# A change to a kernel

A Trainium2 kernel in Tile. Each change is traced through the code before it is run; then its result is given, and at the end why.

## The inputs

From the reference program:

~~~python
kernel_name = 'mk_gnn_preln_d1_gnn_r8_3d1fe4'
_drawn_inputs = setup_inputs
def setup_inputs(seed: int=0):
    np.random.seed(seed)
    _w = jnp.asarray
    def _rec_inputs():
        import jax
        import jax.numpy as jnp
        _gk = jax.random.key(seed)
        x = -0.0002117 + 1 * jax.random.normal(jax.random.fold_in(_gk, 1), (12500, 256), jnp.float32)
        src = jax.random.randint(jax.random.fold_in(_gk, 2), (200000,), 0, 12500, jnp.int32)
        dst = jax.random.randint(jax.random.fold_in(_gk, 3), (200000,), 0, 12500, jnp.int32)
        _o = jnp.argsort(dst, stable=True)
        src = src[_o]
        dst = dst[_o]
        return (x, src, dst)
    x, src, dst = _rec_inputs()
    def _L0_gnn_setup():
        import jax, jax.numpy as jnp
        import numpy as np
        N = 12500
        D = 256
        E = 37500
        BN_EPS = 1e-05
        def _batchnorm(x, gamma, beta):
            mean = jnp.mean(x, axis=0)
            var = jnp.var(x, axis=0)
            return (x - mean) * jax.lax.rsqrt(var + BN_EPS) * gamma + beta
        key = jax.random.key(seed)
        ks = jax.random.split(key, 8)
        h = jax.random.normal(ks[0], (N, D), dtype=jnp.float32)
        edge_index = jax.random.randint(ks[1], (2, E), 0, N, dtype=jnp.int64)
        W1 = jax.random.normal(ks[2], (D, 2 * D), dtype=jnp.float32) / np.sqrt(D)
        b1 = jnp.zeros((2 * D,), dtype=jnp.float32)
        g1 = jnp.ones((2 * D,), dtype=jnp.float32)
        bt1 = jnp.zeros((2 * D,), dtype=jnp.float32)
        W2 = jax.random.normal(ks[3], (2 * D, D), dtype=jnp.float32) / np.sqrt(2 * D)
        b2 = jnp.zeros((D,), dtype=jnp.float32)
        g2 = jnp.ones((D,), dtype=jnp.float32)
        bt2 = jnp.zeros((D,), dtype=jnp.float32)
        eps_gin = jnp.zeros((), dtype=jnp.float32)
        return {'h': h, 'edge_index': edge_index, 'W1': W1, 'b1': b1, 'g1': g1, 'bt1': bt1, 'W2': W2, 'b2': b2, 'g2': g2, 'bt2': bt2, 'eps_gin': eps_gin}
    _L0_gnn_all = _L0_gnn_setup()
    _L0_gnn_in = {k: v for k, v in _L0_gnn_all.items() if k in ('W1', 'b1', 'g1', 'bt1', 'W2', 'b2', 'g2', 'bt2', 'eps_gin')}
    del _L0_gnn_all
    return {'x': x, 'src': src, 'dst': dst, 'L0_gnn_W1': _L0_gnn_in['W1'], 'L0_gnn_b1': _L0_gnn_in['b1'], 'L0_gnn_g1': _L0_gnn_in['g1'], 'L0_gnn_bt1': _L0_gnn_in['bt1'], 'L0_gnn_W2': _L0_gnn_in['W2'], 'L0_gnn_b2': _L0_gnn_in['b2'], 'L0_gnn_g2': _L0_gnn_in['g2'], 'L0_gnn_bt2': _L0_gnn_in['bt2'], 'L0_gnn_eps_gin': _L0_gnn_in['eps_gin']}
def setup_inputs(seed=0):
    import zlib
    import numpy as np
    out = dict(_drawn_inputs(seed))
    spreads = {'L0_gnn_b1': (0.0, 0.8),
     'L0_gnn_g1': (1.0, 0.2),
     'L0_gnn_bt1': (0.0, 0.302),
     'L0_gnn_b2': (0.0, 0.8),
     'L0_gnn_g2': (1.0, 0.2),
     'L0_gnn_bt2': (0.0, 0.1)}
    factors = {}
    for name, (base, spread) in spreads.items():
        noise = np.random.default_rng([zlib.crc32(name.encode()), seed]).standard_normal(out[name].shape)
        drawn = base * np.exp(spread * noise) if base else spread * noise
        out[name] = jnp.asarray(drawn.astype(out[name].dtype))
    for name, factor in factors.items():
        out[name] = (out[name] * factor).astype(out[name].dtype)
    return out
~~~

## The kernel

This version passes the check below. Parts that the changes do not touch are left out, as marked.

~~~python
import functools
from contextlib import ExitStack
import concourse.bass as bass
import concourse.tile as tile
from concourse import mybir
# ... lines 6 to 11 stand in the diff
PSUM = bass.MemoryType.PSUM
DRAM = bass.MemoryType.DRAM
# ... lines 14 to 28 stand in the diff
CLOSE = 5
@with_exitstack
def kernel_body(
    ctx: ExitStack,
# ... lines 33 to 46 left out
):
    nc = tc.nc
    N, D = x.shape
    E = src.shape[0]
    H = w1.shape[1]
    DC = D // P
    HC = H // P
    CH = P * R
    NCH = -(-N // CH)
    assert N % R == 0 and E // P >= LEAD * GT
    chunks = []
    for g in range(NCH):
        rows = min(CH, N - g * CH)
        chunks.append((g * CH, rows // R))
    NTILE = -(-E // P)
    full_tiles = E // P
    left = E - full_tiles * P
# ... lines 64 to 69 stand in the diff
    consts = ctx.enter_context(tc.tile_pool(name="consts", bufs=1))
    dram = ctx.enter_context(tc.tile_pool(name="dram", bufs=1, space=DRAM))
    h_tab = dram.tile([N, 2 * D], F32, name="h_tab")
    h_one = dram.tile([N, D], F32, name="h_one")
    def move(eng, sb, table, g, store):
        n0, w = chunks[g]
# ... lines 76 to 85 left out
    nc.gpsimd.iota(jp, pattern=[[1, P]], base=0, channel_multiplier=-1)
    ident = consts.tile([P, P], F32, name="ident")
# ... lines 88 to 92 left out
    srcT = consts.tile([P, NBLK * P], I32, name="srcT")
    dstT = consts.tile([P, NBLK * P], F32, name="dstT")
    shift = consts.tile([P, NG], F32, name="shift")
    base = consts.tile([P, NG], F32, name="base")
    flag = consts.tile([1, 1], I32, name="flag")
    col_i = consts.tile([P, WIDE], I32, name="col_i")
    row_i = consts.tile([P, 1], I32, name="row_i")
# ... lines 100 to 106 stand in the diff
    def slots(ga, t, n=1):
        for lo, hi, tile_ in ga:
            if lo <= t < hi:
# ... lines 110 to 129 left out
    at = 0
    for _, n in vec_list:
# ... lines 132 to 134 left out
    with ExitStack() as es:
        raw = es.enter_context(tc.tile_pool(name="raw", bufs=1))
        ps_t = es.enter_context(tc.tile_pool(name="ps_t", bufs=3, space=PSUM))
        ps_v = es.enter_context(tc.tile_pool(name="ps_v", bufs=1, space=PSUM))
        PART = NBLK * P
        whole = E // PART
# ... lines 141 to 154 left out
        at = 0
# ... lines 156 to 193 left out
        first = raw.tile([P, P], F32, name="first")
        nc.gpsimd.memset(first, 0.0)
        nc.gpsimd.memset(first[0:1, :], 1.0)
        pb = ps_v.tile([P, NG], F32, name="pb")
        nc.tensor.matmul(
# ... lines 199 to 204 stand in the diff
        nc.gpsimd.iota(row_i, pattern=[[0, 1]], base=0, channel_multiplier=1)
        for i in range(EARLY):
            for t in reversed(range(GT)):
                k = i * GT + t
                nc.gpsimd.indirect_dma_start(
                    out=slot(early[i], t), out_offset=None, in_=x,
                    in_offset=bass.IndirectOffsetOnAxis(ap=srcF if k == GT - 1 else srcE[:, k : k + 1], axis=0),
                )
        nc.vector.tensor_sub(shift, pb, place)
# ... lines 214 to 229 stand in the diff
            nc.scalar.activation(
                below[:rows, :n], v[:rows, t0 : t0 + n], AF.Relu, bias=zero[:rows], scale=-1.0,
                accum_out=cnt[:rows, 2 * k : 2 * k + 1],
            )
            nc.vector.reduce_max(top[:rows, k : k + 1], v[:rows, t0 : t0 + n], axis=mybir.AxisListType.X)
            nc.vector.tensor_scalar(
# ... lines 236 to 244 stand in the diff
        nc.vector.tensor_scalar(flag, some, 1.0, None, op0=OP.min)
        nc.scalar.copy(vcols, pv)
    st1 = consts.tile([P, HC, NCH, 6], F32, name="st1")
# ... lines 248 to 250 left out
    def merge(st, mv, count, upto):
# ... lines 252 to 254 left out
        both = st[:, :, upto - 1, :].rearrange("p f (k s) -> p f k s", s=3)
# ... lines 256 to 260 left out
    def norm(pool, st, mv, count, gamma, beta, bias, tag, upto=1):
# ... lines 262 to 264 left out
        of = pool.tile([P, count], F32, name="of" + tag)
# ... lines 266 to 276 left out
        sc, of, sd, mean = (t[:, f : f + 1] for t in to)
# ... lines 278 to 294 left out
        nb = ln.tile([P, R], F32, name="nb")
# ... lines 296 to 302 left out
    def fast():
        parts = []
        for n0, w in chunks:
            n = w * R
            parts.append([(c, min(P, n - c * P)) for c in range(-(-n // P))])
        def pieces(g):
            whole = sum(rows == P for _, rows in parts[g])
# ... lines 310 to 312 left out
        def carry(eng, sb, table, g, store):
            n0 = chunks[g][0]
# ... lines 315 to 322 left out
        with ExitStack() as fs:
            keep = fs.enter_context(tc.tile_pool(name="keep", bufs=1))
# ... lines 325 to 330 left out
            h_cols = dram.tile([NCH, P, DC, CH], F32, name="h_cols")
            t_tab = dram.tile([NCH, P, HC, CH], F32, name="t_tab")
            with ExitStack() as es:
# ... lines 334 to 354 stand in the diff
                nc.vector.tensor_copy(col, col_i)
                row = keep.tile([P, 1], F32, name="row")
# ... lines 357 to 362 stand in the diff
                    st = sel.tile([P, n, 3], F32, name="st" + tag, bufs=3)
                    waited = tag == "g" and wait_for(k, nc.vector)
                    for c in reversed(range(0, n, 2)):
# ... lines 366 to 379 left out
                def scale(tag, k):
# ... lines 381 to 384 left out
                    nb = sel.tile([P, n], F32, name="nb" + tag, bufs=3)
                    nc.vector.scalar_tensor_tensor(nb, st[:, :, 1], -1.0, rs, op0=OP.mult, op1=OP.mult)
                    scaled[tag, k] = rs, nb
                def relus(v, rows, to, tag, k):
                    rs, nb = scaled.pop((tag, k))
# ... lines 390 to 413 left out
                def h_halves(g):
# ... lines 415 to 418 left out
                    )
                    carry(nc.sync, both_place.rearrange("p c k d -> p c (k d)"), h_tab, g, store=True)
                def turn(g):
# ... lines 422 to 428 stand in the diff
                            )
                        pcs[g].append(ph)
                def turn_out(g):
# ... lines 432 to 439 left out
                groups = [(t0, min(GT, NTILE - t0)) for t0 in range(0, NTILE, GT)]
                gathered = {i: early[i] for i in range(EARLY)}
                landing = [tc.alloc_semaphore(f"whole{k}") for k in range(AHEAD + 1 + RING)]
# ... lines 443 to 449 stand in the diff
                    if i >= LEAD:
                        pair = rows_pool.tile([P, 2 * GT, D], F32, name="gt")
                        ga = ((0, GT, pair.rearrange("p (t k) d -> p t (k d)", k=2)),)
                    elif k < EARLY:
                        ga = early[k]
                    else:
                        ga = ((0, GT, singles[k - EARLY]),)
                    for t in reversed(range(t0, t0 + n)):
                        rows = left if t == full_tiles else P
                        fetch = nc.gpsimd.indirect_dma_start(
                            out=slot(ga, t - t0)[:rows], out_offset=None, in_=x if i < LEAD else h_tab,
                            in_offset=bass.IndirectOffsetOnAxis(ap=srcT[:rows, t : t + 1], axis=0),
                        )
                        if i < NG - 2:
                            tc.no_tile_sem_insts.add(fetch.ins.name)
                            tc.add_to_no_dep_group(f"rows{i}", fetch.ins)
                            fetch.then_inc(inside if t > t0 else landing[place_of(i)], 16)
                    if i < NG - 2:
                        uses[place_of(i)] += 1
                        arrival[i] = landing[place_of(i)], 16 * uses[place_of(i)]
                    gathered[i] = ga
                def wait_for(i, eng):
                    if i in arrival:
                        eng.wait_ge(*arrival.pop(i))
                        return True
                def behind(i, reader):
                    tc.declare_no_dep(reader.ins, group=f"rows{i}", reason="its engine waits for the group's semaphore")
# ... lines 477 to 481 left out
                def reach(i):
                    lo, hi = span(i)
                    return range(max(lo, 0) // CH, -(-min(hi, N) // CH))
                zc, ohs, summed, zss, ats, placed, slices = {}, {}, {}, {}, {}, {}, {}
                def z_load(c):
                    n = chunks[c][1] * R
                    zc[c] = zcp.tile([P, DC, CH], F32, name="zc")
                    nc.sync.dma_start(zc[c][:, :, :n], h_cols[c, :, :, :n])
                def z_scale(c):
                    n = chunks[c][1] * R
# ... lines 492 to 498 stand in the diff
                        col[:, :P].unsqueeze(1).to_broadcast([P, n, P]),
                        dstT[:, t0 : t0 + n].unsqueeze(2).to_broadcast([P, n, P]),
                        op=OP.is_equal,
                    )
                halves = []
                def sum_place(i):
                    if i >= LEAD:
                        return ps_s.tile([P, 2, D], F32, name="ps")
                    if not halves:
                        pair = ps_s.tile([P, 2, D], F32, name="ps")
                        halves.extend((pair[:, 1, :], pair[:, 0, :]))
                    return halves.pop()
                def sums(i, among=()):
                    t0, n = groups[i]
                    ga, oh = gathered.pop(i), ohs.pop(i)
# ... lines 514 to 516 left out
                    at = {(k + 1) * n // (len(among) + 1): work for k, work in enumerate(among)}
                    for k, j in enumerate(order):
                        if k in at:
                            at[k]()
                        rows = left if t0 + j == full_tiles else P
# ... lines 522 to 529 left out
                def edges_at(i):
                    t0, n = groups[i]
                    w = width(i)
                    off = sel.tile([P, 1], F32, name="off")
                    nc.vector.tensor_sub(off, shift[:, i : i + 1], row)
                    to = sel.tile([P, GT], F32, name="to")
                    nc.vector.tensor_scalar(to[:, :n], dstT[:, t0 : t0 + n], off, None, op0=OP.add)
                    ohs[i] = []
# ... lines 538 to 544 stand in the diff
                            col[:, :w].unsqueeze(1).to_broadcast([P, m, w]),
                            to[:, k : k + m].unsqueeze(2).to_broadcast([P, m, w]),
                            op=OP.is_equal,
                        )
                        ohs[i] += [oh[:, j, :] for j in range(m)]
                def sums_at(i, among=()):
                    t0, n = groups[i]
                    ga, oh, w = gathered.pop(i), ohs.pop(i), width(i)
                    if i < NG - 1:
                        pz = [ps_s.tile([P, 2, D], F32, name="ps")[:, 0, :] for _ in range(DC)]
                    else:
                        pz = [ps_z.tile([P, DC, WIDE], F32, name="pz2")[:, 0, :] for _ in range(DC)]
                    at = {k * n // (len(among) + 1): work for k, work in enumerate(among, 1)}
                    for j in reversed(range(n)):
                        if n - 1 - j in at:
                            at[n - 1 - j]()
                        rows = left if t0 + j == full_tiles else P
                        for d in range(DC):
                            for k in range(2):
                                at_d = k * D + d * P
                                nc.tensor.matmul(
                                    pz[d][:, :w], lhsT=slot(ga, j)[:rows, at_d : at_d + P].bitcast(F32R),
                                    rhs=oh[j][:rows].bitcast(F32R),
                                    start=(j == n - 1 and k == 0), stop=(j == 0 and k == 1),
                                )
# ... lines 570 to 575 stand in the diff
                            zss[i], ps.rearrange("p k d -> p d k"), axis=mybir.AxisListType.X, op=OP.add
                        )
                    else:
                        copy(zss[i], ps)
                def spots(i):
                    ats[i] = sel.tile([P, WIDE], F32, name="at", bufs=3)
                    n = width(i)
                    nc.vector.tensor_scalar(ats[i][:, :n], col[:, :n], shift[:, i : i + 1], None, op0=OP.is_equal)
                def put(i):
# ... lines 585 to 593 stand in the diff
                    lo, hi = span(i)
                    pz = placed.pop(i)
                    for c in reach(i):
                        a, b = max(lo, c * CH, 0), min(hi, (c + 1) * CH, N)
                        side = zc[c][:, :, a - c * CH : b - c * CH]
                        if isinstance(pz, list):
                            for d in range(DC):
                                nc.vector.tensor_add(side[:, d, :], pz[d][:, a - lo : b - lo], side[:, d, :])
                            continue
                        nc.vector.tensor_add(side, pz[:, :, a - lo : b - lo], side)
                def slice_of(c, f):
                    n = chunks[c][1] * R
# ... lines 606 to 612 stand in the diff
                            rhs=zc[c][:, d, :n], start=(d == 0), stop=(d == DC - 1),
                        )
                    slices[c, f] = ph
                    if f == HC - 1:
                        del zc[c]
                def take(c, f, copy=nc.scalar.copy):
# ... lines 619 to 625 stand in the diff
                    copy(ts[:, :n], ph[:, :n])
                    eng.dma_start(t_tab[c, :, f, :n], ts[:, :n])
                def finish(c):
# ... lines 629 to 634 left out
                        relu_of(pair0[f // DC], f)
                    for part in (2, 3):
                        for k in range(DC):
# ... lines 638 to 647 stand in the diff
                    gather(i)
                for i in range(FRONT):
                    edges(i)
                for k in range(2):
                    look(gathered[k], GT // 2, "g", k)
                    root("g", k)
                scale("g", 0)
                relus(gathered[0], GT, gathered[0], "g", 0)
                look_chunk(0)
# ... lines 657 to 677 stand in the diff
                    if i + 1 < LEAD:
                        relus(gathered[i + 1], GT, gathered[i + 1], "g", i + 1)
                    if i < NCH:
# ... lines 681 to 695 left out
                        h_halves(i)
                    for c in scales.get(i, ()):
                        z_scale(c)
# ... lines 699 to 705 stand in the diff
                    queue = queue[1:]
                    def slice_ups():
                        for c, f in taken:
                            slice_of(c, f)
# ... lines 710 to 721 stand in the diff
                        gather(i + AHEAD)
                    if i == DIRECT - 1:
                        for part, place in enumerate(pair0):
                            nc.sync.dma_start(place, t_tab[part // 2, :, part % 2 * DC : part % 2 * DC + DC, :])
                    if i < DIRECT:
                        spots(i)
                    if i + FRONT < DIRECT:
# ... lines 729 to 735 stand in the diff
                        sums_at(i)
                        merge(st1, mv1, HC, NCH - 1)
                    while near < i:
                        if near < DIRECT:
# ... lines 740 to 743 left out
                        if near < DIRECT:
                            put(near)
                        near += 1
# ... lines 747 to 753 stand in the diff
                        slice_of(c, f)
                        take(c, f)
                    ready = [functools.partial(slice_and_take, c, f) for c, f in queue if c < NCH - 1]
# ... lines 757 to 765 left out
                    queue = []
                assert added == near == NG and whole == NCH and not zc, list(zc)
            tin = fs.enter_context(tc.tile_pool(name="tin", bufs=1, reuse_waits="tile"))
            ax, az, by, bv = ([], [], [], [])
            for k in range(2):
                for side, name in ((ax, "ax"), (az, "az"), (by, "by"), (bv, "bv")):
                    side.append(tin.tile([P, DC, CH], F32, name=f"{name}{k}"))
            ax.append(tin.tile([P, DC, CH], F32, name="ax2"))
            mid = tin.tile([P, DC, CH], F32, name="mid")
            cuts = tin.tile([P, 2, CH], F32, name="cuts")
            both = tin.tile([P, 2, CH], F32, name="third")
# ... lines 777 to 779 left out
            late = fs.enter_context(tc.tile_pool(name="late", bufs=1, reuse_waits="tile"))
# ... lines 781 to 784 left out
            xin = fs.enter_context(tc.tile_pool(name="xin", bufs=XIN, reuse_waits="tile"))
# ... lines 786 to 798 left out
            with tc.tile_pool(name="ps_y", bufs=2, space=PSUM, reuse_waits="tile") as ps_y:
# ... lines 800 to 987 left out
            with tc.tile_pool(name="ps_o", bufs=4, space=PSUM, reuse_waits="tile") as ps_o:
# ... lines 989 to 1031 left out
    def general():
        NT = -(-(N + P + 1) // P) * P
        agg = [dram.tile([NT, D], F32, name=f"agg{k}") for k in range(COPIES)]
        with ExitStack() as gs_:
            keep = gs_.enter_context(tc.tile_pool(name="gkeep", bufs=1))
# ... lines 1037 to 1040 left out
            spare = keep.tile([P, 1], F32, name="spare")
# ... lines 1042 to 1049 left out
            with tc.tile_pool(name="gln", bufs=3) as ln, tc.tile_pool(name="zer", bufs=1) as zp:
# ... lines 1051 to 1074 left out
            with ExitStack() as es:
                ps_row = es.enter_context(tc.tile_pool(name="ps_row", bufs=2, space=PSUM))
# ... lines 1077 to 1079 left out
                acc = es.enter_context(tc.tile_pool(name="acc", bufs=4))
# ... lines 1081 to 1083 left out
                def gather(i):
                    t0, n = groups[i]
                    gs = []
                    for t in range(t0, t0 + n):
                        gt = gat.tile([P, D], F32, name="ggt")
                        nc.gpsimd.indirect_dma_start(
                            out=gt, out_offset=None, in_=h_one,
                            in_offset=bass.IndirectOffsetOnAxis(ap=srcT[:, t : t + 1], axis=0),
                        )
                        gs.append(gt)
                    gathered[i] = gs
                def add_up(i):
                    q, n = groups[i]
                    row = ps_row.tile([P, GROUP, P], F32, name="row")
# ... lines 1098 to 1101 left out
                    same = sel.tile([P, GROUP, P], F32, name="same")
# ... lines 1103 to 1108 left out
                    shift = sel.tile([P, GROUP], F32, name="shift")
# ... lines 1110 to 1139 left out
            with tc.tile_pool(name="zin", bufs=3) as zin, tc.tile_pool(
# ... lines 1141 to 1222 left out
                    ot = ysb.tile([P, R, D], F32, name="got")
                    nc.vector.tensor_add(ot[:w], po[:w], xt[:w])
                    move(nc.scalar, ot, out, g, store=True)
    off = nc.values_load(flag, min_val=0, max_val=1, skip_runtime_bounds_check_because="it is 0 or 1")
# ... lines 1227 to 1248 left out
    shape = tuple(inputs["x"].shape)
# ... lines 1250 to 1254 left out
~~~

## The check

Each version is built for the chip and then run in the instruction-level simulator with its race detector on. The run must end, and the outputs must be finite and agree with the reference within bounds. A version can fail by a data race, a semaphore race, a deadlock, NaN or inf, wrong values, a read of memory that it has not written, or a refusal by the build. The simulator fills memory that was never written with NaN and refuses most reads of bytes that still belong to an earlier tile. Tile gives a tile its slot at its first write; tiles of one tag take their slots in the order in which the code first writes them, while other ready work may be reordered; a deadlock over slots is found when the kernel is built. The race detector takes semaphore waits and drains, with what follows from them, as order. Queue order serves between TensorE's matmuls and transposes, except in the row-tile case below; on another engine it does not order a compute instruction's write after an earlier compute instruction's read, whatever the distance. It also counts as data races, when nothing orders them, two engines on one PSUM bank and 32-partition quadrant, reads included; two matmuls from different row tiles of one tiling mode into one bank and quadrant; and two Pool instructions in which different Q7 cores both read or both write the same 16 partitions, the cores being counted from each operand's start partition. A wait on an engine's compute instruction covers its earlier compute instructions. Most reads of SBUF or PSUM bytes last written under another tensor's name are refused, padding included.

## Change 1, to the kernel above

~~~diff
--- before.py
+++ after.py
@@ -6,6 +6,7 @@
 from concourse._compat import with_exitstack
 F32 = mybir.dt.float32
 F32R = mybir.dt.float32r
+F8 = mybir.dt.float8e4
 I32 = mybir.dt.int32
 AF = mybir.ActivationFunctionType
 OP = mybir.AluOpType
@@ -14,15 +15,21 @@
 P = 128
 R = 4
 EPS = 1e-5
-GT = 12
+GT = 10
 MARGIN = 64
 AHEAD = 4
 LEAD = 30
 EARLY = 2
 FRONT = 2
-RING = 4
+RING = 3
 LOW = 8
+HIGH = 4
 XIN = 1
+SETS = 2
+JOINT = 12
+WIN = 12
+BLK = 10
+PACE = 2
 COPIES = 2
 GROUP = 4
 GAHEAD = 3
@@ -64,6 +71,17 @@
     NG = -(-NTILE // GT)
     assert max(LEAD, NCH) < NG - CLOSE
     STEP = -(-N * P * GT // E)
+    LINE = NG - SETS * JOINT
+    LAST = LINE - CLOSE
+    ENTER = [LAST - 1 - -(-JOINT // PACE)]
+    ENTER = [(LEAD + ENTER[0]) // 2, ENTER[0]]
+    zones = [range(ENTER[z] + z * JOINT, ENTER[z] + (z + 1) * JOINT) for z in range(SETS)]
+    counted = [i for zone in zones for i in zone]
+    line = [i for i in range(NG) if i not in counted]
+    pos = {i: k for k, i in enumerate(line)}
+    NT = len(counted) * GT
+    ROWS = GT * WIN
+    assert ENTER[0] > LEAD + 4 and GT * WIN <= P and zones[-1][-1] < NG - CLOSE - 2
     WIDE = P + 2 * MARGIN
     NBLK = -(-max(NTILE, NG * GT) // P)
     PU = -(-max(NTILE, NG * GT) // NBLK)
@@ -100,7 +118,7 @@
     srcE = consts.tile([P, EARLY * GT], I32, name="srcE")
     srcF = consts.tile([P, 1], I32, name="srcF")
     lands = [
-        (consts.tile([P, LOW, D], F32, name=f"gta{k}"), consts.tile([P, GT - LOW, D], F32, name=f"gtb{k}"))
+        (consts.tile([P, LOW, D], F32, name=f"gta{k}"), consts.tile([P, HIGH, D], F32, name=f"gtb{k}"))
         for k in range(EARLY)
     ]
     early = [((0, LOW, a), (LOW, GT, b)) for a, b in lands]
@@ -199,6 +217,12 @@
             pb, lhsT=first, rhs=dstT[:, : NG * GT].rearrange("p (g t) -> p g t", t=GT)[:, :, 0],
             start=True, stop=True,
         )
+        pf = ps_v.tile([P, NT], F32, name="pf")
+        for z, zone in enumerate(zones):
+            nc.tensor.matmul(
+                pf[:, z * JOINT * GT : (z + 1) * JOINT * GT], lhsT=first,
+                rhs=dstT[:, zone[0] * GT : (zone[-1] + 1) * GT], start=True, stop=True,
+            )
         place = raw.tile([P, NG], I32, name="place")
         nc.gpsimd.iota(place, pattern=[[STEP, NG]], base=-MARGIN, channel_multiplier=0)
         nc.gpsimd.iota(col_i, pattern=[[1, WIDE]], base=0, channel_multiplier=0)
@@ -214,16 +238,20 @@
         nc.vector.tensor_copy(base, pb)
         rel = raw.tile([P, NG * GT], F32, name="rel")
         relative(rel, pb)
+        within = raw.tile([P, NT], F32, name="within")
+        for z, zone in enumerate(zones):
+            at = slice(z * JOINT * GT, (z + 1) * JOINT * GT)
+            nc.vector.tensor_sub(within[:, at], dstT[:, zone[0] * GT : (zone[-1] + 1) * GT], pf[:, at])
         below = raw.tile([P, NG * GT], F32, name="below")
-        top = raw.tile([P, 3], F32, name="top")
-        cnt = raw.tile([P, 6], F32, name="cnt")
+        top = raw.tile([P, 4], F32, name="top")
+        cnt = raw.tile([P, 8], F32, name="cnt")
         nc.vector.memset(cnt, 0.0)
-        ends = raw.tile([P, 2], F32, name="ends")
-        for k, end in enumerate((P, 2 * MARGIN + 1)):
+        ends = raw.tile([P, 3], F32, name="ends")
+        for k, end in enumerate((P, 2 * MARGIN + 1, WIN)):
             nc.vector.memset(ends[:, k : k + 1], float(1 - end))
         zero = raw.tile([P, 1], F32, name="zero")
         nc.vector.memset(zero, 0.0)
-        checks = [(rel, 0, P, full_tiles, 0), (shift, 0, P, NG, 1)]
+        checks = [(rel, 0, P, full_tiles, 0), (shift, 0, P, NG, 1), (within, 0, P, NT, 2)]
         if left:
             checks.append((rel, full_tiles, left, 1, 0))
         for k, (v, t0, rows, n, e) in enumerate(checks):
@@ -236,9 +264,9 @@
                 cnt[:rows, 2 * k + 1 : 2 * k + 2], top[:rows, k : k + 1], ends[:rows, e : e + 1], 0.0,
                 op0=OP.add, op1=OP.max,
             )
-        pc = ps_v.tile([P, 6], F32, name="pc")
+        pc = ps_v.tile([P, 8], F32, name="pc")
         nc.tensor.matmul(pc[:1, :], lhsT=ones, rhs=cnt, start=True, stop=True)
-        both = raw.tile([1, 6], F32, name="both")
+        both = raw.tile([1, 8], F32, name="both")
         nc.vector.tensor_copy(both, pc[:1, :])
         some = raw.tile([1, 1], F32, name="some")
         nc.vector.reduce_sum(some, both, axis=mybir.AxisListType.X)
@@ -334,21 +362,95 @@
                 rows_pool = es.enter_context(tc.tile_pool(name="rows", bufs=RING))
                 sel = es.enter_context(tc.tile_pool(name="sel", bufs=2))
                 zcp = es.enter_context(tc.tile_pool(name="zc", bufs=4))
-                tsp = es.enter_context(tc.tile_pool(name="ts", bufs=4))
+                tsp = es.enter_context(tc.tile_pool(name="ts", bufs=2))
                 ps_i = es.enter_context(tc.tile_pool(name="ps_i", bufs=1, space=PSUM))
                 ps_s = es.enter_context(tc.tile_pool(name="ps_s", bufs=2, space=PSUM))
                 ps_z = es.enter_context(tc.tile_pool(name="ps_z", bufs=2, space=PSUM))
-                ps_t = es.enter_context(tc.tile_pool(name="ps_t2", bufs=3, space=PSUM))
+                wide = es.enter_context(tc.tile_pool(name="wide", bufs=1))
+                unit = es.enter_context(tc.tile_pool(name="unit", bufs=2))
+                banks = {}
+                bank_stack = ExitStack()
+                def open_banks(**sizes):
+                    bank_stack.close()
+                    for name, bufs in sizes.items():
+                        banks[name] = bank_stack.enter_context(
+                            tc.tile_pool(name="ps_" + name, bufs=bufs, space=PSUM, reuse_waits="tile")
+                        )
+                es.push(bank_stack)
+                open_banks(t=3)
                 es.enter_context(tc.manual_schedule())
                 lead = [rows_pool.tile([P, 2 * GT, D], F32, name="gt") for _ in range(RING)]
-                singles = [lead[2][:, :GT, :], lead[2][:, GT:, :], lead[3][:, :GT, :]]
-                x_places = [lead[0][:, R * k : R * (k + 1), :] for k in range(4)]
-                h_places = [lead[0][:, R * k : R * (k + 1), :] for k in (4, 5)] + [lead[1][:, :R, :]]
+                acc = wide.tile([P, JOINT, 2 * D], F32, name="acc")
+                spread = wide.tile([P, JOINT * GT * P // 4], F32, name="spread")
+                acc_rows = acc.rearrange("p j (k d) -> p (j k) d", d=D)
+                singles = [
+                    spread[:, : GT * D].rearrange("p (t d) -> p t d", d=D),
+                    acc_rows[:, :GT, :], acc_rows[:, GT : 2 * GT, :],
+                ]
+                x_places = [lead[1][:, R * k : R * (k + 1), :] for k in range(4)]
+                h_places = [lead[0][:, R * k : R * (k + 1), :] for k in range(3)]
                 col_places = [
-                    lead[1][:, R * k : R * (k + 1), :].rearrange("p c d -> p (c d)").rearrange("p (d n) -> p d n", d=DC)
-                    for k in (1, 2)
+                    lead[2][:, R * k : R * (k + 1), :].rearrange("p c d -> p (c d)").rearrange("p (d n) -> p d n", d=DC)
+                    for k in range(2)
                 ]
-                both_place = lead[3][:, GT : GT + 2 * R, :].rearrange("p (c k) d -> p c k d", k=2)
+                both_place = lead[0][:, 3 * R : 5 * R, :].rearrange("p (c k) d -> p c k d", k=2)
+                digits = spread.bitcast(F8).rearrange("p (j t b) -> p j t b", t=GT, b=P)
+                ring = [
+                    tile_[:, 2 * k : 2 * k + 2, :].rearrange("p k d -> p (k d)")
+                    for pair in lands for tile_ in pair for k in range(tile_.shape[1] // 2)
+                ]
+                places_of = [slice(zone[0] * GT, (zone[-1] + 1) * GT) for zone in zones]
+                lowT = srcT.bitcast(F32)
+                spare = acc_rows[:, 2 * GT :, :].rearrange("p k d -> p (k d)")
+                def prepare():
+                    at = 0
+                    def scratch(rows, cols, kind=F32):
+                        nonlocal at
+                        at += cols
+                        return spare[:rows, at - cols : at].bitcast(kind)
+                    small = ps_z.tile([P, 2, D], F32, name="pz2")
+                    tops, spot = small[:, 0, : JOINT * GT], small[:ROWS, 1, : len(counted)]
+                    where = scratch(GT, ROWS, I32)
+                    nc.gpsimd.iota(where, pattern=[[1, ROWS]], base=0, channel_multiplier=-WIN)
+                    wheref, beyond, pick = (scratch(GT, ROWS) for _ in range(3))
+                    nc.vector.tensor_copy(wheref, where)
+                    nc.vector.tensor_scalar(beyond, wheref, 0.0, None, op0=OP.is_ge)
+                    nc.vector.scalar_tensor_tensor(pick, wheref, float(WIN), beyond, op0=OP.is_lt, op1=OP.mult)
+                    heads, begin = (scratch(GT, len(counted), I32) for _ in range(2))
+                    headf, off = (scratch(GT, len(counted)) for _ in range(2))
+                    part, partf = scratch(P, JOINT * GT, I32), scratch(P, JOINT * GT)
+                    for z, zone in enumerate(zones):
+                        of = slice(z * JOINT, (z + 1) * JOINT)
+                        nc.scalar.dma_start(
+                            heads[:, of],
+                            bass.AP(
+                                tensor=dst.tensor, offset=dst.offset + zone[0] * GT * P,
+                                ap=[[P, GT], [GT * P, JOINT], [1, 1]],
+                            ),
+                        )
+                        nc.gpsimd.iota(
+                            begin[:, of], pattern=[[STEP, JOINT]], base=STEP * zone[0] - MARGIN, channel_multiplier=WIN
+                        )
+                        here = places_of[z]
+                        nc.tensor.matmul(
+                            tops, lhsT=ident[:, 0:1].to_broadcast([P, P]), rhs=dstT[:, here], start=True, stop=True
+                        )
+                        nc.vector.tensor_sub(dstT[:, here], dstT[:, here], tops)
+                        nc.vector.tensor_scalar(part, srcT[:, here], 7, None, op0=OP.arith_shift_right)
+                        nc.vector.tensor_copy(partf, part)
+                        nc.vector.scalar_tensor_tensor(
+                            dstT[:, here], partf, float(WIN), dstT[:, here], op0=OP.mult, op1=OP.add
+                        )
+                        nc.vector.tensor_scalar(part, srcT[:, here], P - 1, None, op0=OP.bitwise_and)
+                        nc.vector.tensor_copy(lowT[:, here], part)
+                    nc.vector.tensor_copy(headf, heads)
+                    nc.vector.tensor_sub(off, headf, begin)
+                    nc.tensor.matmul(spot, lhsT=pick, rhs=off, start=True, stop=True)
+                    for z, zone in enumerate(zones):
+                        nc.vector.tensor_scalar(
+                            shift[:ROWS, zone[0] : zone[-1] + 1], spot[:, z * JOINT : (z + 1) * JOINT],
+                            row[:ROWS], None, op0=OP.add,
+                        )
                 near_pe = ps_i.tile([P, WIDE + NG], F32, name="col")
                 col, start = near_pe[:, :WIDE], near_pe[:, WIDE:]
                 nc.vector.tensor_copy(start, base)
@@ -357,6 +459,7 @@
                 nc.vector.tensor_copy(row, row_i)
                 relative(dstT, start)
                 nc.vector.tensor_scalar(shift, shift, row, None, op0=OP.add)
+                prepare()
                 moments, scaled = {}, {}
                 def look(v, pairs, tag, k):
                     n = 2 * pairs
@@ -422,7 +525,7 @@
                     ht = hts.pop(g)
                     pcs[g] = []
                     for d in range(DC):
-                        ph = ps_t.tile([P, CH], F32, name="ph")
+                        ph = banks["t"].tile([P, CH], F32, name="ph")
                         for c in range(len(parts[g])):
                             nc.tensor.transpose(
                                 ph[:, c * P : (c + 1) * P], ht[:, c, d * P : (d + 1) * P], ident
@@ -443,7 +546,7 @@
                 inside = tc.alloc_semaphore("inside")
                 uses, arrival = [0] * len(landing), {}
                 def place_of(i):
-                    return i % (AHEAD + 1) if i < LEAD else AHEAD + 1 + i % RING
+                    return i % (AHEAD + 1) if i < LEAD else AHEAD + 1 + pos[i] % RING
                 def gather(i):
                     t0, n = groups[i]
                     k = i % (AHEAD + 1)
@@ -492,7 +595,7 @@
                     nc.scalar.activation(zc[c][:, :, :n], zc[c][:, :, :n], AF.Copy, scale=gin1)
                 def edges(i):
                     t0, n = groups[i]
-                    ohs[i] = sel.tile([P, GT, P], F32, name="oh", bufs=FRONT + 2)
+                    ohs[i] = sel.tile([P, GT, P], F32, name="oh", bufs=FRONT + 1)
                     oh = ohs[i][:, :n, :]
                     nc.vector.tensor_tensor(
                         oh.bitcast(F32R) if i >= LEAD else oh,
@@ -538,7 +641,7 @@
                     per = GT * P // w
                     for k in range(0, n, per):
                         m = min(per, n - k)
-                        oh = sel.tile([P, GT, P], F32, name="oh", bufs=FRONT + 2)
+                        oh = sel.tile([P, GT, P], F32, name="oh", bufs=FRONT + 1)
                         oh = oh.rearrange("p t c -> p (t c)")[:, : m * w].rearrange("p (t c) -> p t c", c=w)
                         nc.vector.tensor_tensor(
                             oh.bitcast(F32R),
@@ -570,6 +673,12 @@
                     placed[i] = pz
                 def hold(i, copy=nc.scalar.copy):
                     zss[i] = sel.tile([P, D], F32, name="zs", bufs=3)
+                    if i in counted:
+                        nc.vector.tensor_reduce(
+                            zss[i][:ROWS], acc[:ROWS, counted.index(i) % JOINT, :].rearrange("p (k d) -> p d k", k=2),
+                            axis=mybir.AxisListType.X, op=OP.add,
+                        )
+                        return
                     ps = summed.pop(i)
                     if i >= LEAD:
                         nc.vector.tensor_reduce(
@@ -585,9 +694,10 @@
                     zs, at = zss.pop(i), ats.pop(i)
                     pz = ps_z.tile([P, DC, WIDE], F32, name="pz2")
                     n = width(i)
+                    rows = ROWS if i in counted else P
                     for d in range(DC):
                         nc.tensor.matmul(
-                            pz[:, d, :n], lhsT=zs[:, d * P : (d + 1) * P], rhs=at[:, :n], start=True, stop=True
+                            pz[:, d, :n], lhsT=zs[:rows, d * P : (d + 1) * P], rhs=at[:rows, :n], start=True, stop=True
                         )
                     placed[i] = pz
                 def add(i):
@@ -606,7 +716,7 @@
                     if c == NCH - 1 and f >= 2:
                         ph = ps_z.tile([P, DC, WIDE], F32, name="pz2").rearrange("p d w -> p (d w)")
                     else:
-                        ph = ps_t.tile([P, CH], F32, name="ph")
+                        ph = banks["t"].tile([P, CH], F32, name="ph")
                     for d in range(DC):
                         nc.tensor.matmul(
                             ph[:, :n], lhsT=w1s[:, d, f * P : (f + 1) * P],
@@ -619,7 +729,7 @@
                     n = chunks[c][1] * R
                     ph = slices.pop((c, f))
                     nc.vector.bn_stats(st1[:, f, c, :], ph[:, :n])
-                    keep_t(c, f, ph, copy, nc.scalar)
+                    keep_t(c, f, ph, copy, nc.sync)
                 def keep_t(c, f, ph, copy, eng):
                     n = chunks[c][1] * R
                     ts = tsp.tile([P, CH], F32, name="ts")
@@ -638,10 +748,113 @@
                             relu_of(pair0[part], part % 2 * DC + k)
                     for f in range(HC):
                         keep_t(c, f, slices.pop((c, f)), nc.vector.tensor_copy, nc.sync)
-                def first(c):
-                    return min(i for i in range(NG) if c in reach(i))
-                def last(c):
-                    return max(i for i in range(NG) if c in reach(i))
+                touching = {c: [i for i in range(NG) if c in reach(i)] for c in range(NCH)}
+                def added_at(i):
+                    if i in counted:
+                        k = counted.index(i)
+                        return ENTER[k // JOINT] + k % JOINT // PACE
+                    return min(i + 4, LEAD) if pos[i] < LEAD else pos[i] + 1
+                blocks = [(a * P, min(P, N - a * P)) for a in range(-(-N // P))]
+                NB = len(blocks)
+                units = []
+                for z in range(SETS):
+                    for r in range(-(-NB // BLK)):
+                        for j in range(JOINT):
+                            units.append((z, r, j, z * NB + r * BLK + BLK * j // JOINT, min(BLK, NB - r * BLK)))
+                least = [min(u[3] for u in units[k:]) for k in range(len(units))]
+                marked, fill_of, counts, products = {}, {}, {}, {}
+                loaded = 0
+                def h_loads(n):
+                    nonlocal loaded
+                    upto = least[n] + len(ring) if n < len(units) else 0
+                    upto = min(upto, max(u[3] + u[4] for u in units))
+                    while loaded < upto:
+                        n0, rows = blocks[loaded % NB]
+                        nc.sync.dma_start(ring[loaded % len(ring)][:rows], h_tab[n0 : n0 + rows, :])
+                        loaded += 1
+                def tiles_of(n):
+                    z, _, j, _, _ = units[n]
+                    at = zones[z][j] * GT
+                    return slice(at, at + GT)
+                def marks(n):
+                    if n >= len(units):
+                        return
+                    z, r, j, b0, nb = units[n]
+                    if r == 0:
+                        nc.vector.tensor_tensor(
+                            digits[:, j], col[:, :P].unsqueeze(1).to_broadcast([P, GT, P]),
+                            lowT[:, tiles_of(n)].unsqueeze(2).to_broadcast([P, GT, P]), op=OP.is_equal, saturate=False,
+                        )
+                    mk = unit.tile([P, GT, BLK * WIN], F8, name="mk")
+                    done = 0
+                    while done < nb:
+                        a0 = (b0 + done) % NB
+                        m = min(nb - done, NB - a0)
+                        w = m * WIN
+                        nc.vector.scalar_tensor_tensor(
+                            mk[:, :, done * WIN : done * WIN + w],
+                            col[:, :w].unsqueeze(1).to_broadcast([P, GT, w]), float(a0 * WIN),
+                            dstT[:, tiles_of(n)].unsqueeze(2).to_broadcast([P, GT, w]),
+                            op0=OP.add, op1=OP.is_equal, saturate=False,
+                        )
+                        done += m
+                    marked[n] = mk
+                def fill(n, t0, m):
+                    _, _, j, _, nb = units[n]
+                    w = nb * WIN
+                    if n not in counts:
+                        counts[n] = unit.tile([P, BLK, ROWS], F32, name="counts")
+                    pm = banks["c"].tile([P, CH], F32, name="pm")[:, : m * w].rearrange("p (t w) -> p t w", w=w)
+                    for k in range(m):
+                        nc.tensor.matmul(
+                            pm[:, k, :], lhsT=digits[:, j, t0 + k, :], rhs=marked[n][:, t0 + k, :w],
+                            start=True, stop=True,
+                        )
+                    nc.scalar.copy(
+                        counts[n][:, :nb, :].bitcast(F32R).rearrange("p a (t d) -> p t a d", d=WIN)[:, t0 : t0 + m],
+                        pm.rearrange("p t (a d) -> p t a d", d=WIN),
+                    )
+                def weigh(n, k0, k1):
+                    _, _, _, b0, nb = units[n]
+                    if k0 == 0:
+                        products[n] = ps_z.tile([P, DC, WIDE], F32, name="pz2").rearrange("p d w -> p (d w)")
+                    for k in range(k0, min(k1, nb)):
+                        rows = blocks[(b0 + k) % NB][1]
+                        nc.tensor.matmul(
+                            products[n][:ROWS], lhsT=counts[n][:rows, k, :].bitcast(F32R),
+                            rhs=ring[(b0 + k) % len(ring)][:rows].bitcast(F32R),
+                            start=(k == 0), stop=(k == nb - 1),
+                        )
+                def collect(n):
+                    _, r, j, _, _ = units[n]
+                    got = products.pop(n)[:ROWS]
+                    del counts[n]
+                    if r == 0:
+                        nc.scalar.copy(acc[:ROWS, j, :], got)
+                    else:
+                        nc.vector.tensor_add(acc[:ROWS, j, :], got, acc[:ROWS, j, :])
+                def fills_of(n):
+                    nb = units[n][4]
+                    per = CH // (nb * WIN)
+                    return [(t, min(per, GT - t)) for t in range(0, GT, per)]
+                def close_unit(n):
+                    weigh(n, 0, BLK)
+                    collect(n)
+                def unit_step(n):
+                    z = units[n][0]
+                    open_ = n - 1 if n and units[n - 1][0] == z and n - 1 in counts else None
+                    if n == 0:
+                        marks(0)
+                    h_loads(n)
+                    marks(n + 1)
+                    todo = fills_of(n)
+                    for k, (t0, m) in enumerate(todo):
+                        if open_ is not None and k == 2:
+                            weigh(open_, 0, BLK // 2)
+                        fill(n, t0, m)
+                    if open_ is not None:
+                        weigh(open_, 0 if len(todo) < 3 else BLK // 2, BLK)
+                        collect(open_)
                 for g in range(3):
                     x_chunk(g)
                 for i in range(EARLY, min(AHEAD, NG)):
@@ -657,21 +870,22 @@
                 root("c", 0)
                 queue, loads, scales, taken = [], {}, {}, []
                 for c in range(NCH):
-                    k = min(max(first(c) - 2, c + 2), NG - CLOSE - 1)
+                    begins = min(added_at(i) for i in touching[c])
+                    k = min(max(begins - 5, c + 2), LAST - 1)
                     loads.setdefault(k, []).append(c)
-                    scales.setdefault(min(max(first(c) + 1, c + 3), NG - CLOSE), []).append(c)
-                    assert c + 1 < k <= first(c) + 4 and c < LEAD - AHEAD
+                    scales.setdefault(min(max(begins - 2, c + 3), LAST), []).append(c)
+                    assert c + 1 < k < begins and c < LEAD - AHEAD
                 added = whole = 0
-                for i in range(NG - CLOSE):
+                for i in range(LEAD):
                     before = added
-                    gather(i + AHEAD)
+                    gather(line[i + AHEAD])
                     if 0 < i <= NCH:
                         turn(i - 1)
                     if i + 1 < LEAD:
                         scale("g", i + 1)
                     if i < NCH:
                         scale("c", i)
-                    edges(i + FRONT)
+                    edges(line[i + FRONT])
                     if i >= 2:
                         spots(i - 2)
                         hold(i - 2)
@@ -699,7 +913,7 @@
                     def puts():
                         if i >= 3:
                             put(i - 3)
-                    while last(whole) < before:
+                    while touching[whole][-1] < before:
                         queue += [(whole, f) for f in range(HC)]
                         whole += 1
                     taken = queue[:1]
@@ -710,12 +924,74 @@
                     sums(i, (puts, slice_ups))
                     for c in loads.get(i, ()):
                         z_load(c)
-                near = NG - CLOSE - 2
                 for c, f in taken:
                     take(c, f)
-                put(near - 1)
-                for i in range(near, NG - CLOSE):
-                    spots(i)
+                while added <= LEAD - 4:
+                    add(added)
+                    added += 1
+                assert added == LEAD - 3 and LEAD > NCH
+                done = set(range(added))
+                open_banks(c=2, t=1)
+                marks_from = 0
+                times = []
+                for z in range(SETS):
+                    lo, hi = (LEAD, ENTER[0] - 1) if z == 0 else (ENTER[z - 1] + 1, ENTER[z] - 1)
+                    each = len(units) // SETS
+                    times += [lo + k * (hi - lo) / each for k in range(each)]
+                assert each % JOINT == 0
+                ran = 0
+                for s in range(LEAD, LAST):
+                    i = line[s]
+                    gather(line[s + AHEAD])
+                    for c in loads.get(s, ()):
+                        z_load(c)
+                    fresh = [line[s - 1]]
+                    if s == LEAD:
+                        spots(LEAD - 2)
+                        hold(LEAD - 2)
+                        fresh = [LEAD - 3, LEAD - 2, LEAD - 1]
+                    for z in range(SETS):
+                        if s == ENTER[z]:
+                            close_unit(ran - 1)
+                        if s >= ENTER[z]:
+                            fresh += zones[z][PACE * (s - ENTER[z]) : PACE * (s - ENTER[z] + 1)]
+                    for k in fresh:
+                        if k not in zss:
+                            spots(k)
+                            hold(k)
+                    for c in scales.get(s, ()):
+                        z_scale(c)
+                    edges(line[s + FRONT])
+                    def place_all():
+                        for k in fresh:
+                            put(k)
+                            add(k)
+                            done.add(k)
+                    def slice_now():
+                        if queue:
+                            c, f = queue.pop(0)
+                            slice_of(c, f)
+                            take(c, f)
+                    now = []
+                    while ran + len(now) < len(units) and times[ran + len(now)] < s + 1:
+                        now.append(ran + len(now))
+                    ran += len(now)
+                    works = [functools.partial(unit_step, n) for n in now]
+                    works.insert(min(1, len(works)), functools.partial(sums, i))
+                    works.insert(min(2, len(works)), place_all)
+                    works.insert(min(4, len(works)), slice_now)
+                    if len(queue) > 3:
+                        works.insert(1, slice_now)
+                    for work in works:
+                        work()
+                    while whole < NCH and all(k in done for k in touching[whole]):
+                        queue += [(whole, f) for f in range(HC)]
+                        whole += 1
+                assert ran == len(units) and not counts
+                open_banks(t=3)
+                added = near = NG - CLOSE - 1
+                assert done == set(range(added)), sorted(set(range(added)) - done)
+                spots(near)
                 DIRECT = NG - 2
                 for i in range(NG - CLOSE, NG + 1):
                     if i + AHEAD < NG:
@@ -729,7 +1005,7 @@
                         edges(i + FRONT)
                     if DIRECT <= i + 1 < NG:
                         edges_at(i + 1)
-                    for c in scales.get(i, ()):
+                    for c in scales.get(i - NG + LINE, ()):
                         z_scale(c)
                     if i == NG - 1:
                         assert whole == NCH - 1
@@ -747,7 +1023,7 @@
                     while added < near:
                         add(added)
                         added += 1
-                    while whole < NCH and last(whole) < added:
+                    while whole < NCH and touching[whole][-1] < added:
                         queue += [(whole, f) for f in range(HC)]
                         whole += 1
                     def slice_and_take(c, f):
~~~

### Trace

1. Inventory, in diff order.
- Constants: F8; GT 10, RING 3, HIGH 4, SETS 2, JOINT 12, WIN 12, BLK 10, PACE 2. Derived: zones, `line`, `pos`, NT, ROWS.
- `lands`: the second tile is HIGH wide.
- Setup: PSUM `pf`, SBUF `within`, third check; `top`, `cnt`, `ends`, `pc`, `both` grow.
- Pools: `ts` 2, `wide`, `unit`, `open_banks`; `acc`, `spread`, moved `singles` and places, `digits`, `ring`, `lowT`.
- `prepare()` rewrites `dstT`, `srcT` and `shift` columns of the zones.
- `place_of` uses `pos`; `oh` has FRONT+1 buffers.
- `hold`/`put` take counted groups; `slice_of`/`turn` use `banks`; `take` stores on sync.
- New `h_loads`, `marks`, `fill`, `weigh`, `collect`, `unit_step`.
- First loop ends at LEAD, a new loop runs LEAD..LAST, and the tail is adjusted.

2. Numbers. NTILE=1563, so NG=157, last group 3 tiles, STEP=80. LINE=133, LAST=128, ENTER=[75,121]. Zones are 75..86 and 133..144. NT=240, ROWS=120. The asserts hold: 75>34, 120<=128, 144<150. NB=98, 10 rounds, 120 units a set, 240 in all.

3. Setup checks. `pf` is 960 B, two matmuls into disjoint columns. The second `start=True` clears bits, not data, which is what the Trainium skill's PSUM page states, so both halves survive. `cnt` reaches column 2*3+1=7 of 8 and is memset. A tile of 128 edges spans about 8 nodes; reaching 12 is a tail of nearly four sigma, so the fast path is expected. Other `ps_v` tags are left out, so that bank total cannot be formed.

4. Does `prepare` fit and compute the right thing? Scratch: 120+360+48+48+240=816 of 1024 columns in `spare`. `tops` broadcasts row 0 of each tile, leaving 0..11 in `dstT`; block*12 is added; `lowT` gets src & 127. `spot[c]` = head - base - 12t, plus row c gives head + d - lo, the spot that `spots` compares. Each vector op has at most one PSUM tensor input. Iotas start at partition 0, so the same core owns the lines. Counted columns of `srcT` are never used by a gather, since gathers go through `line`. Closed.

5. Does RING=3 with AHEAD=4 deadlock? `gather(line[s+4])` needs the slot of line[s+1], freed by sums one step later. Only Pool's gathers queue behind it, and line[s+1] was gathered at step s-3. PE needs nothing behind the blocked fetch. Semaphore `pos % 3` is incremented again only after the slot's sums, which follow its wait. No cycle.

6. `oh`, 3 buffers: steady state holds s, s+1, s+2. Tail: at i=154 the buffers are 154 plus at most two of 155 (per=5 at width 256); at i=155, two plus one for group 156 (3 tiles). It fits.

7. PSUM in the new loop: 1 (`col`) + 2 + 2 + 3 = 8 both before and after `open_banks(c=2, t=1)`. `pm` holds 4*120=480 or 5*96=480 floats, one bank. `products` uses 512 floats, one bank, closed inside each step.

8. SBUF: old rows+oh+ts 98304+24576+8192=131072 B. New 61440+24576+15360+15360+4096+2400+9600=132832 B. Growth is small.

9. Is `acc` overwritten before `hold` reads it? Set 1 units run from s=76, about 2.7 a step. s=76 collects j=0,1 (held by 75); s=77 collects j=2,3,4 (held through 5 before the works); s=78 5,6,7 (held through 7); s=79 8,9 (held through 9); s=80 10,11 and round 1's j=0 (held through 11). Tight but correct. `close_unit(119)` falls at s=75, before those holds.

10. `digits[:, j]` is rewritten only at r==0, after the previous set's last fill of that j. F8 holds 0 and 1 exactly. `counts` is written for all ten t before `weigh`, through an F32R view. Whether the builder takes `saturate=False` or the three-dim `heads` source is not something the printed lines decide.

11. Ring occupancy. Length: (8//2 + 4//2)*2 = 12 places. Start offsets `BLK * j // JOINT` for j=0..11: 0,0,1,2,3,4,5,5,6,7,8,9. Each unit reads at most 10 blocks from its b0. Can `h_loads` replace a block still wanted? `upto = least[n] + len(ring)` frees every block below `least[n]`, a minimum over units n and later. But `unit_step(n)` calls `h_loads(n)` first and only afterwards `weigh(open_, ...)` with open_=n-1, which `least[n]` does not cover.

12. By hand. n=0: least 0, loads blocks 0..11. n=1: least 0, no load; then `weigh(0)` reads 0..9, fine. n=2: least[2]=1, upto=13, so block 12 goes to `ring[12 % 12]`=ring[0]. Then `weigh(1, 0, 5)` has b0=0, k=0 and reads `ring[0]`, expecting block 0. Tile sees weigh(0)'s read, then the DMA write, then weigh(1)'s read, and orders them so. The matmul multiplies block 0's counts with nodes 1536..1663. No race and no unwritten read: the wrong rows are finite.

13. Middle trip: n=6, least 5, upto 17, block 16 into ring[4]; `weigh(5)` has b0=4 and wants block 4 there. Round edge: n=12, b0=10, upto 22, block 21 into ring[9], while unit 11 (b0=9) wants block 9. Does the cap `max(u[3]+u[4])` help? It bites only near the very end. `close_unit` makes no load before its weigh and is fine.

14. Size: 10 of 12 groups lose their first block in nearly every round, about 1 source block in 10. Of 24*1280=30720 edges, some 2500 take another node's row, each one of about 16 in its node's sum. That reaches well over a thousand output rows at the scale of a normalised feature, far beyond rounding. `acc` feeds `hold`, `put`, then z, with no correction.

15. Weighing. No earlier certain fault in build, slots, semaphores or banks was found; unseen lines and builder options leave some doubt. The ring overwrite is certain on every schedule that takes the fast path. The forecast is a run that ends with finite outputs differing from the reference, because `h_loads(n)` replaces the first block of unit n-1 before its `weigh`.

Verdict before the run: it gives wrong values (chance of passing: 5 in 100).

### Result

The version deadlocked.

~~~text
DeadlockException: Deadlock detected!
Tile zc_9665 (needed by I-9666, InstDMACopy from kernel.py::592) is waiting for a slot of tag 'zc' (without tag= or offset=, a tile's tag is its name) of pool 'zc' (bufs=4); all of that tag's slots are held by zc_7659, zc_8670, zc_9408, zc_9522.
Tile gt_9634 (needed by I-9637, InstDMACopy from kernel.py::562) is waiting for a slot of tag 'gt' (without tag= or offset=, a tile's tag is its name) of pool 'rows' (bufs=3); all of that tag's slots are held by gt_9234, gt_9377, gt_9491.
If the tiles on a line above must be live at the same time, raise bufs= for their tag or give some of them another tag.
[cut]
~~~

## Trying a fix

The message shows a fifth `zc` load against `bufs=4`. Given the placement iota's spans, `added_at` starts chunk 14 at 77 and ends chunk 10 at 72. `begins - 5` thus issues load 14 at step 72 while 10, 11, 12 and 13 hold the slots; chunk 10's last slice comes at 75. Sync stops there, and later `h_loads` queue behind it, so `weigh` keeps the tensor queue from that slice. The `gt` wait follows. Chunks 15, 23 and 24 load too early likewise (78, 117, 124; slots free at 79, 120, 125). A load must follow its predecessor's last slice; timing costs no SBUF, unlike a fifth buffer. Separately, as steps 11 to 13 found, `h_loads` must retain unit `n - 1`'s first block.

~~~diff
--- before.py
+++ after.py
@@ -767,5 +767,5 @@
                 def h_loads(n):
                     nonlocal loaded
-                    upto = least[n] + len(ring) if n < len(units) else 0
+                    upto = least[max(n - 1, 0)] + len(ring) if n < len(units) else 0
                     upto = min(upto, max(u[3] + u[4] for u in units))
                     while loaded < upto:
@@ -872,7 +872,8 @@
                 for c in range(NCH):
                     begins = min(added_at(i) for i in touching[c])
-                    k = min(max(begins - 5, c + 2), LAST - 1)
+                    freed = max(added_at(i) for i in touching[c - 4]) + 4 if c >= 4 else 0
+                    k = min(max(begins - 5, c + 2, freed), LAST - 1)
                     loads.setdefault(k, []).append(c)
-                    scales.setdefault(min(max(begins - 2, c + 3), LAST), []).append(c)
+                    scales.setdefault(min(max(begins - 2, c + 3, k + 1), LAST), []).append(c)
                     assert c + 1 < k < begins and c < LEAD - AHEAD
                 added = whole = 0
~~~

Loads 14, 15, 23 and 24 move to steps 76, 80, 121 and 126, each after its slot's last slice. Their scales fall at 77, 81, 122 and 127, still before the first add. The ring holds 12 blocks from the open unit's start, and a unit reads at most 10, so it stays fed and intact. No memory is added. Left-out lines, race rules and the new count matmuls, never yet simulated, keep the doubt; a pass is somewhat likelier than not. Chance of passing: 66 in 100.

The patched version was refused by the build.

~~~text
DOES NOT COMPILE: [INTERNAL_ERROR] [NCC_INLA001] Unhandled exception with message: === BIR verification failed ===
Reason: Instruction output is consumed by FP32r matmult I-3620 but is not rounded to FP32r
Instruction: I-200
Opcode: DMACopy
Instruction Source: (DMACopy: I-200)Source Kernel "kernel:"File "kernel.py",line 233
Output index: 0
Argument AP:
Access Pattern: [[2048,128],[1,256]]
Offset: 1792
Memory Location: {gta0_79}@SB<0,33408>(128x8192)#Internal DebugInfo: <gta0_79||[128, 8, 256]>
[cut]
~~~

### A second try, on top of the first

The run shows the first deadlock gone: the schedule was built, and a fault it hid now shows. The verifier rejects an FP32r matmul, I-3620, whose operand location `gta0_79` is also written by I-200, a gather whose output is not rounded. Offset 1792 is row 7 of `gta0`: the last row of `ring[3]`. The early gathers put raw `x` there; the change's `ring` aliases `lands`, and `weigh` reads it with `.bitcast(F32R)`. That `h_loads` rewrites it from `h_tab` first evidently does not satisfy the check. Later `gt` tiles are separate tensors. The ring could have either its own storage, 24576 B more as a further tile, or an fp32 read. `weigh` is the only F32R reader of `lands`, so both its operands become plain F32; counts and stored halves keep their values.

~~~diff
--- before.py
+++ after.py
@@ -822,6 +822,6 @@
                         rows = blocks[(b0 + k) % NB][1]
                         nc.tensor.matmul(
-                            products[n][:ROWS], lhsT=counts[n][:rows, k, :].bitcast(F32R),
-                            rhs=ring[(b0 + k) % len(ring)][:rows].bitcast(F32R),
+                            products[n][:ROWS], lhsT=counts[n][:rows, k, :],
+                            rhs=ring[(b0 + k) % len(ring)][:rows],
                             start=(k == 0), stop=(k == nb - 1),
                         )
~~~

With no FP32r reader left on `gta` and `gtb` tiles, the rounding rule has nothing to refuse there. Fp32 operands of 120 columns against 512 are legal in one bank, as `slice_of` already runs, and small counts are exact. Timing shifts but queue order and waits stay. The risk is that the simulator now judges the race rules, the F8 marks and the values for the first time; those were recounted without a fault found. Chance of passing: 70 in 100.

The patched version passed the check.

The pass confirms the whole patched version for the check; it was not run on a chip. It cures the faults. Given up are FP32r in `weigh` and some load lead: chunks 14 and 23 load four steps later, 15 and 24 two. One sentence of the first try is loose: for unit 119, which starts at 99, the ring begins at block 98 and ends at 109, and the unit reads 99 to 106, so it still fits. No run tested the ring hunk alone; calling `h_loads(n)` after `collect(open_)` would mend that place too. The spans and "`weigh` is the only F32R reader of `lands`" rest partly on left-out lines.

## Why change 1 failed

The rule that decides the first fault comes from the message and the code: a further tile of a tag needs a release that is not issued behind its own wait. Before the change, groups entered in order, each chunk's load and slices followed that order, and `take` stored on the scalar queue.

The second rule comes from the build's refusal: where an FP32r matmul reads a tensor, an earlier write of raw kernel input into that tensor that is not rounded to FP32r can be refused, even if the bytes are rewritten before the matmul reads them. The refusal names a gather that an earlier phase ran into the same tensor. Before the change, no printed line read `lands` as FP32r: `early` serves groups below `LEAD`, and the later groups have `gt` tiles of their own.

On a chip. The build stops while the instructions are being ordered, so no program exists and nothing reaches a chip.

The trace in hindsight. No step counted live `zc` tiles. Step 5 closed with "No cycle" after looking only at gathers and `sums`; the slots of `gt` are sound in themselves but stall once TensorE does. Evaluating `begins` around `ENTER[0]`=75 would have shown the crowding. The old `assert c + 1 < k <= first(c) + 4` became `k < begins`, which bounds nothing live.

Step 15's "No earlier certain fault in build, slots" therefore rested on an unmade count, and so did its forecast of a run that ends. Nor did a step ask who else writes the tiles that `ring` reuses; step 10 left only `saturate=False` and the `heads` source open to the builder.

Steps 11 to 13 hold up on recount: `least[2]`=1, so `upto`=13 and `ring[0]` is replaced before `weigh(1, 0, 5)`. No run showed that fault by its values. The patched version does not have it: `h_loads` now goes by `least[max(n - 1, 0)]`, which keeps the open unit's first block.

To carry over. When a change makes groups enter out of order, tabulate for each chunk the load step and the step of its last slice around each entry point, and compare the number live with `bufs`. Also check what the waiting load holds up on its own queue. Where a change reuses a tile for an FP32r operand, list every writer of that tile, those of earlier phases included.
